# A change to a kernel

A Trainium2 kernel in raw Bass. Each change is traced through the code before it is run; then its result is given, and at the end why.

## The inputs

The reference program's inputs, by name, type and shape:

~~~text
L0_attn_x: float32 [2, 2048, 512]
L0_attn_norm_scale: float32 [512]
L0_attn_in_proj_w: float32 [512, 2312]
L0_attn_conv_weight: float32 [4, 1024]
L0_attn_conv_bias: float32 [1024]
L0_attn_A_log: float32 [8]
L0_attn_dt_bias: float32 [8]
L0_attn_D: float32 [1024]
L0_attn_out_proj_w: float32 [1024, 512]
L0_ffn_router_w: float32 [64, 512]
L0_ffn_router_bias: float32 [64]
L0_ffn_gate_w: float32 [64, 128, 512]
L0_ffn_up_w: float32 [64, 128, 512]
L0_ffn_down_w: float32 [64, 512, 128]
L0_ffn_sh_gate_w: float32 [2, 512, 512]
L0_ffn_sh_up_w: float32 [2, 512, 512]
L0_ffn_sh_down_w: float32 [2, 512, 512]
~~~

## The kernel

This version passes the check below. Parts that the changes do not touch are left out, as marked.

~~~python
from contextlib import ExitStack
import concourse.bass as bass
from concourse import mybir
ALU = mybir.AluOpType
ACT = mybir.ActivationFunctionType
F32 = mybir.dt.float32
F32R = mybir.dt.float32r
BF16 = mybir.dt.bfloat16
U32 = mybir.dt.uint32
AX_X = mybir.AxisListType.X
P = 128
BATCH, SEQ, D = 2, 2048, 512
T = BATCH * SEQ
# ... lines 14 to 16 left out
ROW = D + 2 * K + 1
R_WEIGHT, R_SLOT, R_TOKEN = D, D + K, D + 2 * K
FS = 1024
CF = FS // P
TILES = T // P
LN_EPS, RMS_EPS = 1e-5, 1e-6
BR = 512
NR = T // BR
TR = BR // P
BS = 256
NS = T // BS
TS = BS // P
UN = CF // 2
POS = 3 * UN
XB = 3
PIECE = 2048
SHW = 2 * KD * FS + CF * D
PIECES = SHW // PIECE
PAIRS = E // 2
EU = 3
EY = 5
EW = KD * 2 * F + D
PAIR_UNIT = (NR + 1) * UN + 3
LATE = NR + 1 + XB
HALF = T + P
CLEARS = 6
HR = 3
FROM_MEMORY = range(2, 12)
OWN = ["late_loaded", "x_stored", "added", "merged", "merged_near", "slots_cleared", "acc_cleared", "last_read"] + [
    f"rows_sent{u}" for u in range(HR)]
DI, NH, DS, CONV = 1024, 8, 128, 4
HP = DI // NH
CI = DI // P
BM = 256
NM = T // BM
TM = BM // P
XM = 3
LO_AT = 32
CR = LO_AT + NH
PROJ = 2 * DI + NH + 2 * DS
SPLIT_COL = NH + 6 * P
IN_WIDTHS = [NH] + [2 * P] * ((PROJ - NH) // (2 * P))
SHARED_AT = 2 * 4 * SHW
HS_AT = SHARED_AT + 8384
ROUTED_AT = HS_AT + 41792
LINE = 256
def is_(n, value):
    return isinstance(n, int) and n == value
def wait(engine, sem, value):
    if not is_(value, 0):
        engine.wait_ge(sem, value)
def wait_apart(c, ne, *waits):
    waits = [(sem, value if isinstance(value, int) else ne.to_reg(value)) for sem, value in waits if not is_(value, 0)]
    ne.wait_ge(c.built, c.BUILT)
    for sem, value in waits:
# ... lines 72 to 74 left out
class Region:
    def __init__(self, nc, tag, first):
        self.nc, self.tag, self.next = nc, tag, first
    def __call__(self, name, shape, dt=F32, like=None, past=0):
# ... lines 79 to 81 left out
        if like is not None:
            self.next += (like + past - self.next) % LINE
        at = self.next
        self.next += (size + 31) // 32 * 32
        return self.nc.alloc_sbuf_tensor_at(f"{self.tag}_{name}", shape, dt, offset=at)
# ... lines 87 to 98 left out
def make_constants(nc, c, pool):
    built = c.built
    g = nc.gpsimd
    g.memset(c.ones[:], 1.0).then_inc(built, 1)
# ... lines 103 to 107 left out
    g.memset(c.picks[:], 0.0).then_inc(built, 1)
# ... lines 109 to 113 left out
    g.affine_select(out=c.upto[:], in_=c.ones[:], compare_op=ALU.is_ge, fill=0.0, base=0,
                    pattern=[[1, P]], channel_multiplier=-1).then_inc(built, 1)
    g.affine_select(out=c.before[:], in_=c.ones[:], compare_op=ALU.is_ge, fill=0.0, base=-1,
# ... lines 117 to 119 left out
    g.affine_select(out=c.picks[:], in_=c.picks[:], compare_op=ALU.not_equal, fill=1.0, base=0,
# ... lines 121 to 124 left out
    g.affine_select(out=c.picks[:], in_=c.picks[:], compare_op=ALU.not_equal, fill=1.0, base=-LO_AT,
# ... lines 126 to 132 left out
    g.tensor_copy(c.ones_bf[:], c.ones[:]).then_inc(built, 1)
# ... lines 134 to 136 left out
def ffn(nc, tag, c, sems, src, acc, xg, turned, shw, routw, routb, ew, first_token, clear_slots, merge_all, prior=None):
# ... lines 138 to 146 left out
    with ExitStack() as ctx:
# ... lines 148 to 150 left out
        f.follow, f.sems = None, {}
        def sem(name):
            f.sems[name] = sems(name)
            return f.sems[name]
        sb = Region(nc, tag, c.first_byte)
        w_hi, w_lo = sb("w_hi", [P, SHW], F32R), sb("w_lo", [P, SHW], F32R)
        w_at, gap = c.first_byte, LINE - 64
        sb = Region(nc, tag, c.first_byte + SHARED_AT)
        hts_hi, hts_lo = [None, None], [None, None]
        hts_hi[0], hts_lo[0] = sb("hts_hi0", [P, KD, BS], F32R, w_at, gap), sb("hts_lo0", [P, KD, BS], F32R, w_at, gap)
        sb = Region(nc, tag, c.first_byte + HS_AT)
# ... lines 162 to 188 left out
        rows = [ex(f"rows{u}", [P, ROW]) for u in range(EU)]
# ... lines 190 to 222 left out
        rows_loaded, w_loaded = [sem(f"rows_loaded{u}") for u in range(EU)], [sem(f"w_loaded{u}") for u in range(EU)]
# ... lines 224 to 226 left out
        added, merged, merged_near, last_read = sem("added"), sem("merged"), sem("merged_near"), sem("last_read")
# ... lines 228 to 259 left out
        pair_added, block_added, n = {}, {}, 0
# ... lines 261 to 270 left out
        block_added[NS - 2] = ALL_ADDED + 32
        def sync(sp):
# ... lines 273 to 277 left out
            def load_pair(q):
                u = q % EU
                if q < EU:
                    for v in range(HR):
                        sp.wait_ge(rows_sent[v], 16 * TR * K * len(range(v, NR, HR)))
                    sp.wait_ge(routed, 1)
                    sp.wait_ge(acc_cleared, 16 * CLEARS)
                else:
                    sp.wait_ge(xt_full, q - EU + 1)
                    sp.wait_ge(weight_ready, q - EU + 1)
                sp.dma_start(rows[u][:], xg_q[q]).then_inc(rows_loaded[u], 16)
                if q >= EU:
                    sp.wait_ge(y_full, q - EU + 1)
                sp.dma_start(w[u][:], ew[q]).then_inc(w_loaded[u], 16)
# ... lines 292 to 298 left out
            def load_turned(b):
                for v in range(2):
                    sp.wait_ge(turned_stored[v], 32 * (KD // 2) * stored(b // 2))
                sp.wait_ge(up_full, (b - 1) * UN)
# ... lines 303 to 313 left out
            def load_router():
                sp.dma_start(r_raw, routw.rearrange("p (k e) -> p k e", k=KD)).then_inc(small_loaded, 16)
                sp.dma_start(rbias[:], routb.to_broadcast([P, E])).then_inc(small_loaded, 16)
# ... lines 317 to 331 left out
            def program():
# ... lines 333 to 345 left out
                for b in range(NS):
                    if b + 1 < NR:
# ... lines 348 to 351 left out
                    if b < NR:
                        store_turned(b, 0)
                    if 1 <= b <= NR + 1:
                        sp.wait_ge(acc_ready, b * TS)
                        sp.dma_start(acc_s[b - 1], xs[:, (b - 1) % XB, :, :]).then_inc(x_stored, 16)
                    if b < NR:
                        for k in range(1, KD):
                            store_turned(b, k)
                    if b + 1 in FROM_MEMORY:
                        load_turned(b + 1)
                    for g in range(b * POS, (b + 1) * POS):
                        q = begins(g)
                        if q and q - 1 + EU < PAIRS:
                            load_pair(q - 1 + EU)
                        if g == b * POS + 6 and b + 2 < LATE:
                            load_xs(b + 2)
                        if g == b * POS + 6 and b == NR + 1:
                            for q in range(EU):
                                load_pair(q)
                if f.follow:
                    f.follow.sp.early()
                for j in range(TS):
                    sp.wait_ge(acc_ready, (NS - 1) * TS + j + 1)
                    sp.dma_start(acc_s[NS - 1][:, j, :], xs[:, (NS - 1) % XB, j, :]).then_inc(x_stored, 16)
                sp.wait_ge(x_stored, 16 * (NR + 1 + TS))
            part = Names()
            part.early, part.program = early, program
            return part
        def gpsimd(pool):
            g_ = nc.gpsimd
            def inv_std(r):
                for at, n in [(0, TS), (TS, TS)] if r == 0 else [(r * TR, TR)]:
                    pool.wait_ge(var_ready, norms(at))
                    g_.tensor_tensor(rstd[:, at:at + n], var_eps[:, at:at + n], c.neg_half[:, 0:n],
                                     ALU.pow).then_inc(rstd_ready, 1)
            def send_rows(r, first, count):
                if first == 0:
                    wait_apart(c, g_, (slots_cleared, 16 if clear_slots else 0), (slot_ready, r + 1))
                for at in range(first, first + count):
                    j = at // K
                    g_.indirect_dma_start(
                        out=xg, out_offset=bass.IndirectOffsetOnAxis(ap=slot_now[r % HR][:, at:at + 1], axis=0),
                        in_=hr[r % HR][:, j, :], in_offset=None, bounds_check=SLOTS - 1,
                        oob_is_err=False).then_inc(rows_sent[r % HR], 16)
            def clear_acc(i):
                first = (NR + 1) * BS
                n = (2 * HALF - first) // (CLEARS * P)
                at = first + i * n * P
                pool.dma_start(acc[at:at + n * P, :].rearrange("(p a) d -> p a d", p=P),
                               zeros[:, 0:D].unsqueeze(1).to_broadcast([P, n, D])).then_inc(acc_cleared, 16)
            def add_block(b, before):
                pool.wait_ge(acc_ready, (b + 1) * TS)
                if before:
                    pool.wait_ge(added, before)
                pool.dma_start(acc_s[b], xs[:, b % XB, :, :], accum_op=ALU.add).then_inc(added, 16)
            def add_pair(q, before):
                wait_apart(c, g_, (y_ready, q + 1), (row_no_ready, q + 1), (added, before))
                g_.indirect_dma_start(
                    out=acc, out_offset=bass.IndirectOffsetOnAxis(ap=row_no[:, q:q + 1], axis=0),
                    in_=y[q % EY][:], in_offset=None, bounds_check=2 * HALF - 1, oob_is_err=True,
                    compute_op=ALU.add).then_inc(added, 16)
            def merge(first, rows, done):
                pool.dma_start(acc[first:first + rows, :], acc[HALF + first:HALF + first + rows, :], accum_op=ALU.add,
                               max_dma_last_dim=8192).then_inc(done, 16)
            def early():
                inv_std(0)
            def program():
# ... lines 419 to 422 left out
                if clear_slots:
                    n = SLOTS // P
                    pool.wait_ge(w_lo_done, PIECES)
                    pool.dma_start(xg.rearrange("(p a) d -> p (a d)", p=P).rearrange("p (n m) -> p n m", n=n),
                                   zeros[:, :].unsqueeze(1).to_broadcast([P, n, ROW])).then_inc(slots_cleared, 16)
                inv_std(1)
                for b in range(1, NR + 2):
                    for u in range(UN):
                        for half, full in enumerate((gate_full, up_full)):
                            n = 2 * u + half
                            if u < UN // 2 and 2 <= b:
                                pool.wait_ge(full, b * UN + u + 1)
                                send_rows(b - 2, TR * K // 2 + 2 * n, 2)
                            if u >= UN // 2 and b <= NR:
                                pool.wait_ge(full, b * UN + u + 1)
                                send_rows(b - 1, 2 * (n - UN), 2)
                        if u == UN // 2 - 1 and b + 1 < NR:
                            inv_std(b + 1)
                    if b <= CLEARS:
                        clear_acc(b - 1)
                pool.wait_ge(acc_cleared, 16 * CLEARS)
                pool.wait_ge(x_stored, 16 * (NR + 1))
                before, freed = 0, None
                for g in range(NS * POS):
                    b, q = sends_block(g), begins(g)
                    if b is not None:
                        add_block(b, before)
                        before, freed = block_added[b], b + XB
# ... lines 451 to 457 left out
                pool.wait_ge(added, ALL_ADDED)
                if f.follow:
                    f.follow.pool.first()
                add_block(NS - 3, ALL_ADDED)
                pool.wait_ge(hs_mid, own(NS - 1) * TS)
                last = xs[:, (NS - 1) % XB, :, :]
                pool.dma_start(last, acc_s[NS - 1], accum_op=ALU.add).then_inc(last_read, 16)
                if merge_all:
                    merge((NS - 2) * BS, BS, merged_near)
                    pool.wait_ge(last_read, 16)
                    pool.dma_start(last, odd_s[NS - 1], accum_op=ALU.add).then_inc(last_read, 16)
                    for i in range(NR - 2):
                        merge(i * BR, BR, merged)
                    pool.wait_ge(added, block_added[NS - 3])
                    merge((NR - 2) * BR, BR, merged)
                    pool.wait_ge(merged_near, 16)
                add_block(NS - 2, ALL_ADDED)
                if f.follow:
                    f.follow.pool.early()
                pool.wait_ge(added, block_added[NS - 2])
                if merge_all:
                    pool.wait_ge(merged, 16 * (NR - 1))
            part = Names()
            part.early, part.program = early, program
            return part
        def scalar(act):
            a = nc.scalar
            def split(o):
# ... lines 486 to 489 left out
                a.activation(w_hi[:, i * PIECE:(i + 1) * PIECE], stage[slot_of[o]], ACT.Copy).then_inc(w_hi_done, 1)
            def normed(b):
# ... lines 492 to 499 left out
                for j in range(TS):
                    at = b * TS + j
                    a.activation(hs[:, j, :], rows_of[:, j, :], ACT.Identity,
                                 bias=neg_mean[:, at:at + 1]).then_inc(hs_mid, 1)
                for j in range(TS):
                    at = b * TS + j
                    act.wait_ge(hs_mid, own(b) * TS - TS + j + 1)
                    a.activation(hs[:, j, :], hs[:, j, :], ACT.Identity,
                                 scale=rstd[:, at:at + 1]).then_inc(hs_ready, 1)
            def turned_s(b, half):
                act.wait_ge(ts_full, 2 * own(b) - 1 + half)
                a.activation(hts_hi[b % 2][:, 2 * half:2 * half + 2, :], turned_in(b, half)[:, :, :], ACT.Copy).then_inc(hts_hi_ready, 1)
# ... lines 512 to 516 left out
            def product_hi(i):
# ... lines 518 to 520 left out
                a.activation(act_hi[:, i % 2, :, :], prod[:, i % 2, :, :], ACT.Copy).then_inc(act_hi_ready, 1)
            def turned_r(r, k):
# ... lines 523 to 528 left out
                a.activation(htr_hi[:, k % 2, :], p_x0[:], ACT.Copy).then_inc(htr_hi_ready, 1)
            def turn_logits(r):
# ... lines 531 to 534 left out
                a.activation(logit_t[:], p_x1[:], ACT.Copy).then_inc(logit_t_ready, 1)
# ... lines 536 to 538 left out
            def rows_out(q):
                act.wait_ge(xt_full, q + 1)
                a.activation(xt[:, q % 2, :, :], p_x0[:, :].rearrange("p (k t) -> p k t", k=KD), ACT.Copy).then_inc(xt_ready, 1)
# ... lines 542 to 546 left out
            def expert_out(q):
                act.wait_ge(y_full, q + 1)
                if q >= EY:
                    act.wait_ge(added, pair_added[q - EY])
                a.activation(y[q % EY][:], p_x2[:], ACT.Copy).then_inc(y_ready, 1)
# ... lines 552 to 571 left out
            def program():
# ... lines 573 to 581 left out
                a.activation(r_both[:, :, 0, :], r_view, ACT.Copy).then_inc(r_split, 1)
# ... lines 583 to 619 left out
        def tensor(pe):
# ... lines 621 to 653 left out
            def down(i):
                b, u = divmod(i, UN)
                pe.wait_ge(act_ready, i + 1)
                if b == 0 and u % 2 == 0:
                    pe.wait_ge(w_lo_done, order.index(UN + u // 2) + 1)
# ... lines 659 to 703 left out
            def turn_rows(q):
                pe.wait_ge(rows_loaded[q % EU], 16 * (q // EU + 1))
# ... lines 706 to 710 left out
            def expert_gate_up(q):
                pe.wait_ge(xt_ready, q + 1)
                pe.wait_ge(w_loaded[q % EU], 16 * (q // EU + 1))
# ... lines 714 to 797 left out
        def vector(dve):
            v = nc.vector
            steps = [0]
            def link(ins):
                steps[0] += 1
                ins.then_inc(dve_step, 1)
                dve.wait_ge(dve_step, steps[0])
# ... lines 805 to 828 left out
            def norm_apply(r):
# ... lines 830 to 832 left out
                for j in range(TR):
                    at = r * TR + j
# ... lines 835 to 879 left out
            def assign_weights(r):
# ... lines 881 to 886 left out
                v.tensor_tensor(hr[u][:, :, R_WEIGHT:R_WEIGHT + K], weight[:],
                                wsum[:].unsqueeze(2).to_broadcast([P, TR, K]), ALU.mult).then_inc(slot_ready, 1)
# ... lines 889 to 903 left out
            def finish(b):
                dve.wait_ge(down_done, (b + 1) * UN)
# ... lines 906 to 911 left out
            def know(q):
                u = q % EU
                token = rows[u][:, R_TOKEN:R_TOKEN + 1]
                dve.wait_ge(rows_loaded[u], 16 * (q // EU + 1))
# ... lines 916 to 955 left out
            def program():
# ... lines 957 to 969 left out
                for b in range(NS):
                    for u in range(UN):
                        i, g = b * UN + u, b * POS + 3 * u
                        routes, turns = b < NR, b + 1 < NS and b + 1 not in FROM_MEMORY
                        if routes and u == 0 and b > 0:
                            norm_apply(b)
                        if u == 0 and 1 <= b <= NR:
                            assign_slots(b - 1)
                        if u == 1 and 1 <= b <= NR:
                            assign_weights(b - 1)
                            if b == NR:
# ... lines 981 to 1001 left out
                        if b + 1 < NR and u == 1:
# ... lines 1003 to 1010 left out
                        if f.follow and b == NS - 1:
                            f.follow.dve.early(u)
                finish(NS - 1)
# ... lines 1014 to 1016 left out
        f.sp, f.pool, f.act, f.pe, f.dve = (
            sync(nc.sync), gpsimd(nc.gpsimd), scalar(nc.scalar), tensor(nc.tensor), vector(nc.vector))
        f.up_full, f.down_done, f.acc_ready, f.added, f.ts_full, f.act_hi_ready, f.y_full = (
            up_full, down_done, acc_ready, added, ts_full, act_hi_ready, y_full)
        f.TURNED = 2 * own(NS - 1)
        f.BEFORE_LAST_ADDED, f.ALL_ADDED = block_added[NS - 2], ALL_ADDED
        return f
def mamba(nc, c, s, src, dst, ins, prior):
# ... lines 1025 to 1033 left out
    SLOT_OF = [0, 1, 2, 3, 0, 1, 2, 3, 2, 0, 1, 0, 1, 0]
# ... lines 1035 to 1039 left out
    J_DT, J_C, J_B, J_TOK, J_CUM = 0, 1, 2, 3, 6
# ... lines 1041 to 1043 left out
    RING = [job for job in range(JOBS) if job not in IN_X + IN_Y]
    with ExitStack() as ctx:
        def ps(name, shape, dt=F32):
            return ctx.enter_context(nc.psum_tensor(f"m_{name}", shape, dt))
        def sem(name):
            return s(f"m_{name}")
        sb = Region(nc, "m", c.first_byte + ROUTED_AT)
        w_at, gap = c.first_byte, LINE - 64
        wi_a = (sb("wi_a_hi", [P, KD, SPLIT_COL - NH], F32R, w_at), sb("wi_a_lo", [P, KD, SPLIT_COL - NH], F32R, w_at))
        w_dt = sb("w_dt", [P, KD, CR], F32R)
        h, bt = sb("h", [P, TM, D]), sb("bt", [P, BM])
        ht_hi, ht_lo = sb("ht_hi", [P, KD, BM], F32R, w_at, gap), sb("ht_lo", [P, KD, BM], F32R, w_at, gap)
        sb.next += (w_at - sb.next) % LINE
        both, x = Region(nc, "m", sb.next), [None] * XM
        stage = [sb("stage0", [P, KD * 2 * P]), sb("stage1", [P, KD * 2 * P])]
        y_hi, y_lo = [both("y_hi0", [P, CI, P], F32R)], [both("y_lo0", [P, CI, P], F32R)]
        nscale, convw, convb, dskip = sb("nscale", [P, KD]), sb("convw", [P, CI, CONV]), sb("convb", [P, CI]), sb("dskip", [P, CI])
        dtb, a_neg = sb("dtb", [P, NH]), sb("a_neg", [P, NH])
# ... lines 1062 to 1080 stand in the diff
        wi_b_hi = sb("wi_b_hi", [P, B_PIECES, KD, 2 * P], F32R)
        wo_hi = sb("wo_hi", [P, CI, D], F32R)
        both = Region(nc, "m", sb.next)
        gate = sb("gate", [P, CI, BM])
# ... lines 1085 to 1088 left out
        xt = sb("xt", [P, CI, BM])
        sb = Region(nc, "m", c.first_byte + SHARED_AT)
        both = Region(nc, "m", sb.next)
        ssm = sb("ssm", [P, CI, HALO + BM])
        stage += [both("stage2", [P, KD * 2 * P]), both("stage3", [P, KD * 2 * P])]
        sb = Region(nc, "m", c.first_byte + HS_AT)
        x[2], x[1] = sb("x2", [P, TM, D]), sb("x1", [P, TM, D])
        cdec_both = sb("cdec", [P, TM, NH, P])
        decay_both = sb("decay", [P, TM, NH, P])
        cdec, decay = [cdec_both[:, j, :, :] for j in range(TM)], [decay_both[:, j, :, :] for j in range(TM)]
# ... lines 1099 to 1104 stand in the diff
            if first < SPLIT_COL:
                return [part[:, :, first - NH:first - NH + n] for part in wi_a]
            i, at = divmod(first - SPLIT_COL, 2 * P)
            return [part[:, i, :, at:at + n] for part in wi_b]
        p_x, p_y, p_cr, p_ab = (ps(name, [P, 2, 512]) for name in ("p_x", "p_y", "p_cr", "p_ab"))
# ... lines 1110 to 1115 left out
        wide = lambda t: t[:, :, :].rearrange("p b (h q) -> p (b h) q", q=BM)
        HH = NH // 2
# ... lines 1118 to 1121 left out
        x_loaded, x_stored = [sem(f"x_loaded{u}") for u in range(XM)], [sem(f"x_stored{u}") for u in range(XM)]
        x_added, odd_loaded = [sem(f"x_added{u}") for u in range(XM)], sem("odd_loaded")
        var_ready, inv_ready, h_ready = sem("var_ready"), sem("inv_ready"), sem("h_ready")
        t_full, ht_hi_ready, ht_ready = sem("t_full"), sem("ht_hi_ready"), sem("ht_ready")
        ab_full, ab_free, cb_full, cb_ready = sem("ab_full"), sem("ab_free"), sem("cb_full"), sem("cb_ready")
        nabs_ready, soft_ready, la_ready = sem("nabs_ready"), sem("soft_ready"), sem("la_ready")
        soft_exp = sem("soft_exp")
        pick_ready, cum_t_ready, cum_hi_ready, cum_lo_ready = (
            sem("pick_ready"), sem("cum_t_ready"), sem("cum_hi_ready"), sem("cum_lo_ready"))
        to_end_ready, ends_ready, etot_ready = sem("to_end_ready"), sem("ends_ready"), sem("etot_ready")
        cr_full, cdec_exp, cdec_ready = sem("cr_full"), sem("cdec_exp"), sem("cdec_ready")
        diff_ready, decay_exp, decay_ready = sem("diff_ready"), sem("decay_exp"), sem("decay_ready")
        tap_ready, conv_ready, halo_ready, xt_ready, gate_ready = (
# ... lines 1135 to 1141 left out
        def piece(i):
            at = stage[SLOT_OF[i]]
            if i < IN_PIECES:
                first, n = sum(IN_WIDTHS[:i]), IN_WIDTHS[i]
                hi, lo = wi(first, n)
                return ins["winp"][:, KD * first:KD * (first + n)], KD * n, [
                    (at[:, k * n:(k + 1) * n], hi[:, k, :], lo[:, k, :], nscale[:, k:k + 1]) for k in range(KD)]
            cols = slice((i - IN_PIECES) * OUTC, (i - IN_PIECES + 1) * OUTC)
            return ins["wout"][:, cols], OUTC, [(at[:, 0:OUTC], flat(wo_hi)[:, cols], flat(wo_lo)[:, cols], None)]
# ... lines 1151 to 1153 left out
        def sync(sp):
            def load_piece(i):
                if i == 2:
                    sp.wait_ge(prior.up_full, (NS - 1) * UN)
# ... lines 1158 to 1161 left out
            def early():
# ... lines 1163 to 1166 left out
                sp.dma_start(dtb[:], ins["dtb"].to_broadcast([P, NH])).then_inc(small_loaded, 16)
                sp.dma_start(a_neg[:], ins["alog"].to_broadcast([P, NH])).then_inc(small_loaded, 16)
                for i in range(STAGES):
                    load_piece(i)
                sp.wait_ge(prior.added, prior.ALL_ADDED)
# ... lines 1172 to 1175 left out
            def program():
# ... lines 1177 to 1179 left out
                sp.wait_ge(prior.added, prior.BEFORE_LAST_ADDED)
                for n in range(NM):
# ... lines 1182 to 1187 left out
                    if n == NM - 2:
                        sp.wait_ge(cleared, CLEARED)
                        phase.follow.sp.early()
# ... lines 1191 to 1195 left out
        def gpsimd(pool):
# ... lines 1197 to 1213 left out
            def block_(n):
                def decay_state(j):
                    pool.wait_ge(etot_ready, n * TM + j + 1)
                    pool.wait_ge(state_ready, n * TM + j + 1)
                    g.tensor_tensor(state_dec[:], state[:], etot[:, j, :].unsqueeze(2).to_broadcast([P, NH, HP]),
                                    ALU.mult).then_inc(state_dec_ready, 1)
                def decay_inputs(j):
# ... lines 1221 to 1223 left out
                    g.tensor_tensor(xs[:], xdt[j][:], to_end[:, j, :].unsqueeze(2).to_broadcast([P, NH, HP]),
                                    ALU.mult).then_inc(xs_ready, 1)
                decay_state(0)
                for i in range(2):
                    pool.wait_ge(cdec_exp, n * 2 + i + 1)
                    part = cdec_both[:, :, i * HH:(i + 1) * HH, :]
                    g.tensor_tensor(part, part, ct[:, :].rearrange("p (j t) -> p j t", j=TM).unsqueeze(2).to_broadcast(
# ... lines 1231 to 1233 left out
                if not is_(n, NM - 1):
                    inv_std(n + 1)
                else:
                    phase.follow.pool.early()
                decay_inputs(0)
                if not is_(n, NM - 1):
# ... lines 1240 to 1255 left out
        def scalar(act):
            a = nc.scalar
            def split(i):
                act.wait_ge(piece_loaded[SLOT_OF[i]], 16 * uses(i))
                for at, hi, _, scale in piece(i)[2]:
                    ins_ = a.activation(hi, at, ACT.Identity if scale is not None else ACT.Copy,
                                        **({"scale": scale} if scale is not None else {}))
                ins_.then_inc(w_hi_done, 1)
            def turned(n):
                for r in range(2):
                    act.wait_ge(t_full, n * 2 + r + 1)
                    a.activation(ht_hi[:, 2 * r:2 * r + 2, :], p_cr[:, r, :].rearrange("p (k t) -> p k t", k=2),
                                 ACT.Copy).then_inc(ht_hi_ready, 1)
            def copy_job(n, job, out, rows=P):
                act.wait_ge(ab_full, n * JOBS + job + 1)
                cols = out.free_size()
                part = ab_of(job)[0:rows, 0:cols]
                a.activation(out, part if len(out.shape) == 2 else part.rearrange("p (j q) -> p j q", j=out.shape[1]),
# ... lines 1274 to 1280 stand in the diff
            def tokens_out(n):
                wait(act, s_full, n * TM)
                copy_job(n, J_TOK, tok[:, :])
            def softplus(n):
                act.wait_ge(nabs_ready, n + 1)
                a.activation(nabs[:], nabs[:], ACT.Exp).then_inc(soft_exp, 1)
                act.wait_ge(soft_exp, n + 1)
                a.activation(nabs[:], nabs[:], ACT.Ln, bias=c.ones[:, 0:1]).then_inc(soft_ready, 1)
            def block_(n):
                def ssm_job(m):
# ... lines 1291 to 1294 left out
                    a.activation(xt[:, m, :], ab_of(J_SSM[m])[:, 0:BM], ACT.Identity,
                                 bias=convb[:, m:m + 1], scale=convw[:, m, HALO:CONV]).then_inc(tap_ready, 1)
                    a.activation(ssm[:, m, HALO:], ab_of(J_SSM[m])[:, 0:BM], ACT.Copy).then_inc(ab_free, 1)
                    if is_(n, 0) and UPFRONT + m < N_PIECES:
# ... lines 1299 to 1304 left out
                a.activation(cum_t[:], ab_of(J_CUM)[0:NH, BM:2 * BM], ACT.Copy).then_inc(cum_t_ready, 1)
                copy_job(n, J_CUM, cum[:, :, :, :].rearrange("p a j h -> p (a j h)"))
                act.wait_ge(cum_t_ready, n + 1)
                wait(act, cr_full, n * TM)
                a.activation(cum_rows[0:NH, :], cum_t[:], ACT.Copy).then_inc(cum_hi_ready, 1)
# ... lines 1310 to 1315 left out
                def carried(i):
                    wait_apart(c, a, (cr_full, n * 2 + i + 1), (y_full, n * TM))
                    for j in range(TM):
                        bias = {"bias": c.cut[:, n:n + 1]} if j == 0 else {}
                        ins_ = a.activation(cdec[j][:, i * HH:(i + 1) * HH, :], wide(p_cr)[:, :, j * P:(j + 1) * P],
# ... lines 1321 to 1330 left out
                def gate_job(m):
                    if m == 0:
                        wait(act, out_full, n * TM)
                    copy_job(n, J_GATE[m], gate[:, m, :])
# ... lines 1335 to 1351 left out
                if is_(n, NM - 1):
                    act.wait_ge(cleared, CLEARED)
                    phase.follow.act.early(0)
                act.wait_ge(ab_free, n * JOBS + J_GATE[7] + 1)
                a.activation(gate[:], gate[:], ACT.Silu).then_inc(gate_ready, 1)
                if not is_(n, NM - 1):
                    turned(n + 1)
                    head(n + 1)
                else:
                    phase.follow.act.early(1)
                for j in range(TM):
# ... lines 1363 to 1368 left out
                    a.activation(y_hi[j][:], xt[:, :, j * P:(j + 1) * P], ACT.Copy).then_inc(y_hi_ready, 1)
                    if more:
                        softplus(n + 1)
                if is_(n, NM - 1):
                    phase.follow.act.early(2)
            def early(u):
                if u == 0:
                    act.wait_ge(small_loaded, 96)
                    a.activation(a_neg[:], a_neg[:], ACT.Exp).then_inc(a_exp, 1)
                    a.activation(w_dt[:, :, NH:LO_AT], c.ones[:, 0:LO_AT - NH].unsqueeze(1).to_broadcast([P, KD, LO_AT - NH]),
                                 ACT.Copy, scale=0.0).then_inc(gap_set, 1)
# ... lines 1380 to 1389 left out
                    split(6)
                    split(7)
                if u == 3:
# ... lines 1393 to 1401 stand in the diff
                head(0)
                tokens_out(0)
                softplus(0)
                act.wait_ge(prior.down_done, NS * UN)
                act.wait_ge(prior.added, prior.BEFORE_LAST_ADDED)
# ... lines 1407 to 1411 left out
        def tensor(pe):
# ... lines 1413 to 1417 left out
            def turn(n):
                pe.wait_ge(h_ready, n * TM + TM)
                wait(pe, diff_ready, n * (TM * NH))
                for k in range(KD):
                    for j in range(TM):
                        mm = t.matmul(p_cr[:, k // 2, (k % 2) * BM + j * P:(k % 2) * BM + (j + 1) * P],
# ... lines 1424 to 1427 left out
            def ab(n, job):
# ... lines 1429 to 1432 left out
                else:
                    at = RING.index(job)
                    before = n * JOBS + RING[at - 2] - (JOBS if at < 2 else 0)
# ... lines 1436 to 1438 left out
            def project_dt(n):
                if is_(n, 0):
                    pe.wait_ge(w_lo_done, 1)
                    pe.wait_ge(gap_set, 1)
                out = ab(n, J_DT)[0:CR, 0:BM]
# ... lines 1444 to 1448 left out
            def project(n, job, col):
                if is_(n, 0):
                    pe.wait_ge(w_lo_done, (col - NH) // (2 * P) + 2)
                out = ab(n, job)[:, 0:BM]
# ... lines 1453 to 1456 left out
                mm.then_inc(ab_full, 1)
            def to_tokens(n):
                pe.wait_ge(ab_free, n * JOBS + J_B + 1)
# ... lines 1460 to 1466 stand in the diff
                mm.then_inc(ab_full, 1)
            def cumulate(n):
                pe.wait_ge(la_ready, n + 1)
# ... lines 1470 to 1478 stand in the diff
                    pe.wait_ge(prior.acc_ready, NS * TS)
                wait(pe, y_read, n * TM)
                for j in range(TM):
# ... lines 1482 to 1484 left out
            def spread(n, i):
                if i == 0:
                    pe.wait_ge(state_ready, n * TM + 1)
                    pe.wait_ge(pick_ready, 1)
                    pe.wait_ge(cum_lo_ready, n + 1)
                else:
# ... lines 1491 to 1497 stand in the diff
                pe.wait_ge(xt_ready, n * 2 + 2)
                if j == 0:
                    wait(pe, out_ready, n * TM)
# ... lines 1501 to 1509 left out
            def y_product(n, j):
# ... lines 1511 to 1518 left out
                for hd in range(NH):
                    out = heads(p_y)[:, hd, :]
                    t.matmul(out, xdt[j][:, hd, :], decay[j][:, hd, :], start=True, stop=False)
                    mm = t.matmul(out, state[:, hd, :], cdec[j][:, hd, :], start=False, stop=True)
                mm.then_inc(y_full, 1)
            def state_product(n, j):
                pe.wait_ge(xs_ready, n * TM + j + 1)
                if is_(n, NM - 1) and j == 0:
# ... lines 1527 to 1531 left out
                for b in range(2):
                    mm = t.matmul(p_cr[:, b, :], btok[:, j, :],
# ... lines 1534 to 1536 left out
            def out_product(n, j):
                pe.wait_ge(y_ready, n * TM + j + 1)
                if is_(n, 0):
# ... lines 1540 to 1551 left out
            def block_(n):
# ... lines 1553 to 1558 left out
                if not is_(n, 0):
# ... lines 1560 to 1570 left out
                if not is_(n, NM - 1):
# ... lines 1572 to 1575 left out
                if not is_(n, NM - 1):
# ... lines 1577 to 1580 left out
                else:
                    pe.wait_ge(cleared, CLEARED)
                    phase.follow.pe.early(0)
                    y_product(n, 1)
                    phase.follow.pe.early(1)
# ... lines 1586 to 1598 left out
        def vector(dve):
            v = nc.vector
            steps = [0]
            def link(ins):
                steps[0] += 1
                ins.then_inc(dve_step, 1)
                dve.wait_ge(dve_step, steps[0])
# ... lines 1606 to 1651 left out
            def time_steps(n):
# ... lines 1653 to 1655 left out
                v.scalar_tensor_tensor(nabs[:], dtv[:], -1.0, dtv[:], ALU.mult, ALU.min).then_inc(nabs_ready, 1)
# ... lines 1657 to 1670 left out
            def mask_cb(n):
                dve.wait_ge(cb_full, n + 1)
                v.tensor_tensor(cb[:], p_y[:, 0, 0:TM * P].rearrange("p (j t) -> p j t", j=TM),
                                c.upto[:].unsqueeze(1).to_broadcast([P, TM, P]), ALU.mult).then_inc(cb_ready, 1)
            def differences(n, i):
                dve.wait_ge(cdec_exp, n * 2 + i + 1)
                dve.wait_ge(y_full, n * TM)
                for at in range(HH):
                    hd = i * HH + at
                    for j in range(TM):
                        v.tensor_scalar(decay[j][:, hd, :], wide(p_cr)[:, at, j * P:(j + 1) * P], cum[:, 0, j, hd:hd + 1],
                                        0.0, ALU.subtract, ALU.min).then_inc(diff_ready, 1)
            def by_cb(n, j):
                dve.wait_ge(cb_ready, n + 1)
                dve.wait_ge(decay_exp, n * 2 + 2)
                v.tensor_tensor(decay[j][:], decay[j][:], cb[:, j, :].unsqueeze(1).to_broadcast([P, NH, P]),
                                ALU.mult).then_inc(decay_ready, 1)
            def convolve(n, m):
                dve.wait_ge(ab_free, n * JOBS + J_SSM[m] + 1)
                for i in range(HALO):
                    ins_ = v.scalar_tensor_tensor(xt[:, m, :], ssm[:, m, i:i + BM], convw[:, m, i:i + 1],
                                                  xt[:, m, :], ALU.mult, ALU.add)
                    if i < HALO - 1:
                        link(ins_)
                ins_.then_inc(conv_ready, 1)
                if is_(n, 0) and UPFRONT + m < N_PIECES:
                    split(UPFRONT + m)
            def times_dt(n, j):
                dve.wait_ge(xtr_full, n * TM + j + 1)
                if is_(n, 0):
# ... lines 1701 to 1704 left out
                for part in parts:
                    ins_ = v.tensor_tensor(xdt[j][:, part, :], heads(p_x)[:, part, :],
                                           dt[:, j, part].unsqueeze(2).to_broadcast([P, NH // len(parts), HP]), ALU.mult)
# ... lines 1708 to 1726 left out
            def add_state(n, j):
                dve.wait_ge(s_full, n * TM + j + 1)
                dve.wait_ge(state_dec_ready, n * TM + j + 1)
                v.tensor_tensor(state[:], state_dec[:], heads(p_cr), ALU.add).then_inc(state_ready, 1)
# ... lines 1731 to 1754 left out
            def program():
                dve.wait_ge(prior.down_done, NS * UN)
                dve.wait_ge(prior.act_hi_ready, NS * UN)
# ... lines 1758 to 1763 stand in the diff
                    more = n + 1 < NM
                    if n > 0:
                        add_out(n - 1, 0)
# ... lines 1767 to 1783 left out
                    if more:
                        dve.wait_ge(conv_ready, n * CI + CI)
                        v.tensor_scalar(ssm[:, :, 0:HALO], ssm[:, :, BM:BM + HALO], c.keep[:, n + 1:n + 2], None,
                                        ALU.mult).then_inc(halo_ready, 1)
                        norm_apply(n + 1)
                    else:
                        dve.wait_ge(cleared, CLEARED)
                        phase.follow.dve.early(0)
# ... lines 1792 to 1803 left out
                    else:
                        add_state(n, 0)
                        phase.follow.dve.early(1)
# ... lines 1807 to 1816 left out
                    else:
                        phase.follow.dve.early(2)
# ... lines 1819 to 1823 left out
        phase.sp, phase.pool, phase.act, phase.pe, phase.dve = (
            sync(nc.sync), gpsimd(nc.gpsimd), scalar(nc.scalar), tensor(nc.tensor), vector(nc.vector))
# ... lines 1826 to 1830 left out
def build(nc, ins, out):
    with ExitStack() as ctx:
        def sb(name, shape, dt=F32):
            return ctx.enter_context(nc.sbuf_tensor(name, shape, dt))
        c = Names()
        c.ones, c.ident, c.upto = sb("ones", [P, P]), sb("ident", [P, P]), sb("upto", [P, P])
        c.before, c.ones_bf = sb("before", [P, P], BF16), sb("ones_bf", [P, P], BF16)
# ... lines 1838 to 1841 left out
        c.picks = sb("picks", [P, NH])
        c.first_byte = (nc.sbuf_base + 31) // 32 * 32
        after_ffn = nc.dram_tensor("after_ffn", (2 * HALF, D), F32).ap()
        after_mamba = nc.dram_tensor("after_mamba", (T, D), F32).ap()
        turned = nc.dram_tensor("turned_rows", (NS, P, 2, KD * BS), F32).ap()
# ... lines 1847 to 1850 left out
        with Phase(nc) as s:
# ... lines 1852 to 1854 left out
            second = state_space.follow = ffn(nc, "b", c, lambda name: own.get(name, first.sems[name]), after_mamba, out,
# ... lines 1856 to 1912 left out
def kernel(**inputs):
# ... lines 1914 to 1918 left out
    ins = {name[3:]: nc.dram_tensor(name, a.shape, mybir.dt.from_np(a.dtype), kind="ExternalInput").ap()
# ... lines 1920 to 1924 left out
~~~

## The check

Each version is built for the chip and then run in the instruction-level simulator with its race detector on. The run must end, and the outputs must be finite and agree with the reference within bounds. A version can fail by a data race, a semaphore race, a deadlock, NaN or inf, wrong values, a read of memory that it has not written, or a refusal by the build. The simulator fills memory that was never written with NaN and refuses most reads of bytes that still belong to an earlier tile. The race detector takes semaphore waits and drains, with what follows from them, as order. Queue order serves between TensorE's matmuls and transposes, except in the row-tile case below; on another engine it does not order a compute instruction's write after an earlier compute instruction's read, whatever the distance. It also counts as data races, when nothing orders them, two engines on one PSUM bank and 32-partition quadrant, reads included; two matmuls from different row tiles of one tiling mode into one bank and quadrant; and two Pool instructions in which different Q7 cores both read or both write the same 16 partitions, the cores being counted from each operand's start partition. A wait on an engine's compute instruction covers its earlier compute instructions. Most reads of SBUF or PSUM bytes last written under another tensor's name are refused, padding included.

## Change 1, to the kernel above

~~~diff
--- before.py
+++ after.py
@@ -1062,19 +1062,19 @@
         assert sb.next <= prior.pairs_end
         x[0], ct = sb("x0", [P, TM, D]), sb("ct", [P, BM])
         early = sb.next
-        dtt = sb("dtt", [CR, BM])
+        dtt = sb("dtt", [P, BM])
         cum_t = Region(nc, "m", early)("cum_t", [NH, BM])
         tok = sb("tok", [P, TM * P + TM * NH])
         btok = tok[:, 0:TM * P].rearrange("p (j n) -> p j n", j=TM)
         dtraw = tok[:, TM * P:]
-        dtv, nabs, dt, la = sb("dtv", [P, TM, NH]), sb("nabs", [P, TM, NH]), sb("dt", [P, TM, NH]), sb("la", [P, TM, NH])
+        dtv, nabs, dt = sb("dtv", [P, TM, NH]), sb("nabs", [P, TM, NH]), sb("dt", [P, TM, NH])
         stats, mv = sb("stats", [P, TM, 6]), sb("mv", [P, TM, 2])
         var2, inv2 = sb("var2", [P, 2, TM]), sb("inv2", [P, 2, TM])
         one_inv, mean_inv = sb("one_inv", [P, TM]), sb("mean_inv", [P, TM])
-        cum_rows = sb("cum_rows", [CR, BM], F32R)
+        cum_rows = sb("cum_rows", [P, BM], F32R)
         cb = sb("cb", [P, TM, P])
         cum = sb("cum", [P, 2, TM, NH])
-        pick = sb("pick", [CR, NH], F32R)
+        pick = sb("pick", [P, NH], F32R)
         to_end, etot = sb("to_end", [P, TM, NH]), sb("etot", [P, TM, NH])
         state_dec = sb("state_dec", [P, NH, HP])
         sb = Region(nc, "m", c.first_byte)
@@ -1099,6 +1099,9 @@
         xdt_both = sb("xdt", [P, TM, NH, HP])
         xdt = [xdt_both[:, j, :, :] for j in range(TM)]
         xs, state = sb("xs", [P, NH, HP]), sb("state", [P, NH, HP])
+        la_wide = sb("la", [P, (TM - 1) * NH + P])
+        la = la_wide[:, 0:TM * NH].rearrange("p (j h) -> p j h", j=TM)
+        assert sb.next <= c.first_byte + ROUTED_AT
         def wi(first, n):
             if first == DT0:
                 return w_dt[:, :, 0:NH], w_dt[:, :, LO_AT:CR]
@@ -1274,7 +1277,7 @@
                              ACT.Copy).then_inc(ab_free, 1)
             def head(n):
                 wait(act, cum_lo_ready, n)
-                copy_job(n, J_DT, dtt[:, :], CR)
+                copy_job(n, J_DT, dtt[0:CR, :], CR)
                 wait(act, cdec_ready, n * TM)
                 copy_job(n, J_C, ct[:, :])
                 copy_job(n, J_B, bt[:, :])
@@ -1393,9 +1396,10 @@
                     turned(0)
                     freed(2)
                     split(8)
-                    a.activation(cum_rows[:].rearrange("p (j t) -> p j t", j=TM),
-                                 c.ones[0:CR, :].unsqueeze(1).to_broadcast([CR, TM, P]), ACT.Copy, scale=0.0)
-                    a.activation(pick[:], c.picks[0:CR, :], ACT.Copy).then_inc(pick_ready, 1)
+                    for rows in (dtt, cum_rows):
+                        a.activation(rows[:].rearrange("p (j t) -> p j t", j=TM),
+                                     c.ones[:, :].unsqueeze(1).to_broadcast([P, TM, P]), ACT.Copy, scale=0.0)
+                    a.activation(pick[:], c.picks[:, :], ACT.Copy).then_inc(pick_ready, 1)
             def freed(u):
                 act.wait_ge(prior.up_full, (NS - 1) * UN + u + 1)
             def program():
@@ -1460,7 +1464,7 @@
                 out = ab(n, J_TOK)
                 for j in range(TM):
                     at = TM * P + j * NH
-                    t.matmul(out[:, at:at + NH], dtt[:, j * P:(j + 1) * P], c.picks[0:CR, :], start=True, stop=True)
+                    t.matmul(out[:, at:at + NH], dtt[:, j * P:(j + 1) * P], c.picks[:, :], start=True, stop=True)
                 for j in range(TM):
                     mm = t.matmul(out[:, j * P:(j + 1) * P], bt[:, j * P:(j + 1) * P], c.ident[:],
                                   is_transpose=True, start=True, stop=True)
@@ -1470,9 +1474,10 @@
                 out = ab(n, J_CUM)
                 for i, m in enumerate((c.upto, c.ones)):
                     t.matmul(out[:, i * TM * NH:(i + 1) * TM * NH], m[:],
-                             la[:, :, :].rearrange("p j h -> p (j h)"), start=True, stop=True)
+                             la_wide[:, 0:TM * NH], start=True, stop=True)
                 for j in range(TM):
-                    mm = t.matmul(out[0:NH, BM + j * P:BM + (j + 1) * P], la[:, j, :], c.upto[:], start=True, stop=True)
+                    mm = t.matmul(out[:, BM + j * P:BM + (j + 1) * P], la_wide[:, j * NH:j * NH + P], c.upto[:],
+                                  start=True, stop=True)
                 mm.then_inc(ab_full, 1)
             def b_by_c(n):
                 if n == 0:
@@ -1491,7 +1496,7 @@
                     pe.wait_ge(diff_ready, (n * 2 + i) * NH)
                 for at in range(HH):
                     hd = i * HH + at
-                    mm = t.matmul(wide(p_cr)[:, at, :], pick[:, hd:hd + 1].to_broadcast([CR, P]),
+                    mm = t.matmul(wide(p_cr)[:, at, :], pick[:, hd:hd + 1].to_broadcast([P, P]),
                                   cum_rows[:, :], start=True, stop=True)
                 mm.then_inc(cr_full, 1)
             def x_to_tokens(n, j):
@@ -1758,6 +1763,7 @@
                 dve.wait_ge(w_lo_done, UPFRONT)
                 v.memset(state[:], 0.0).then_inc(state_ready, 1)
                 v.memset(ssm[:, :, 0:HALO], 0.0).then_inc(halo_ready, 1)
+                link(v.memset(la_wide[:, TM * NH:], 0.0))
                 time_steps(0)
                 decay_steps(0)
                 for n in range(NM):
~~~

### Trace

1. The hunks in order.
 - Layout: `dtt`, `cum_rows` and `pick` grow from CR to P partitions, and `la` leaves the routed region.
 - HS region: `la_wide` of [P, (TM-1)*NH+P] is added after `state`, `la` becomes a view of its first TM*NH columns, and an assert is added.
 - `head`: the copy goes to `dtt[0:CR, :]`.
 - ScalarE `early`, u == 3: zeroes `dtt` as well as `cum_rows`, now on 128 partitions, and copies `pick` from all of `c.picks`.
 - `to_tokens`: contraction over 128 rows.
 - `cumulate`: reads `la_wide`, and its last matmuls write 128 output partitions instead of 8.
 - `spread`: the `pick` broadcast becomes [P, P].
 - VectorE `program`: a linked memset of `la_wide[:, TM*NH:]`.

2. Constants: NH = 8, LO_AT = 32, CR = 40, BM = 256, TM = 2, P = 128. The width of `la_wide` is 1*8+128 = 136 floats, 544 bytes per partition, a multiple of 32.

3. Does the assert hold? The HS region in bytes: `x2` and `x1` are 2*512*4 = 4096 each, 8192 together. `cdec`, `decay` and `xdt` are 2*8*128*4 = 8192 each, 24576. `xs` and `state` are 8*128*4 = 4096 each, 8192. The sum is 40960, and 544 more make 41504. ROUTED_AT - HS_AT is 41792, so 288 bytes remain. The routed region itself shrinks by the 64 bytes of the old `la`, and the widened tensors keep their bytes per partition.

4. Are all bytes of `la_wide` written before PE reads them? `decay_steps` writes columns 0..15 through `la`; its body is left out, but `la` is still a [P, TM, NH] view under the one name. The memset covers 16..135. The slices in `cumulate` are 0..127 for j = 0 and 8..135 for j = 1, both in bounds. The memset precedes `time_steps(0)` and `decay_steps(0)` on VectorE. `pe.wait_ge(la_ready, n + 1)` waits for VectorE's later instruction and so covers the memset, and `link` has VectorE itself wait for it. Nothing in `mamba` writes the tail again, so it is still zero at the `cumulate` of the middle and last blocks.

5. Are the new matmul values right? For j = 0 the stationary columns are la of half 0, la of half 1, then zeros, so output rows 0..7 are the wanted sums, rows 8..15 are sums of the other half, and the rest are zero. For j = 1, rows 0..7 are half 1 and the rest zero. The reader takes `ab_of(J_CUM)[0:NH, BM:2 * BM]`, rows 0..7 only. The other copy, into `cum`, takes 2*2*8 = 32 columns, below 256. The extra rows are never used.

6. Can the wider PSUM output collide? Columns 256..511 lie in the bank of the job's `out`, one 2 KiB bank. The two matmuls before them already write all 128 partitions of that bank, since `m[:]` has 128 columns. No quadrant is newly entered, and ScalarE reads only after `ab_full`. Each matmul is start and stop in one, so the clearing of has_written bits over the bank, which the Trainium skill's PSUM page describes, loses no partial sum.

7. Does the contraction over 128 rows see unwritten or wrong rows? `cum_rows` is zeroed on all 128 partitions; afterwards the printed write puts rows 0..7 in, and the low part belongs at 32..39. `pick` is a whole copy of `c.picks`, which is memset first. Rows 40..127 contribute zero times a finite number. `spread` waits `pick_ready`, whose increment is on the activation after both zeroing ones, so it covers them.

8. `dtt` shares its bytes with `cum_t`, from `Region(nc, "m", early)`. Does `to_tokens` then read bytes last written as `cum_t`? `cum_t` is [NH, BM], partitions 0..7. `head(n)` rewrites `dtt[0:CR, :]`, partitions 0..39, before `to_tokens(n)`. Partitions 40..127 were last written under `dtt` by the zeroing. So every row read carries the right name. `pe.wait_ge(ab_free, n * JOBS + J_B + 1)` waits for ScalarE's copy of J_B in `head`, which follows the `dtt` copy and the zeroing on that engine, so both are covered.

9. Two ScalarE writes now meet on `dtt[0:40]`: the zeroing in `early(3)` and the copy in `head(0)`. At n = 0 the waits on `cum_lo_ready` and `cdec_ready` vanish, leaving `ab_full` >= 1. Is the pair ordered? The Trainium skill gives ScalarE a strict FIFO, so the copy cannot overtake the zeroing in effect. A path through semaphores would be the last `product_hi`, `act_ready`, the last `down`, then the projection. `freed(2)` itself waits only for the third up product. The places of `early(3)` and of the projection are in left-out lines, so the path cannot be read off. The stated rule names a write after an earlier read; here neither access is a read. This stays the weakest place.

10. Does the earlier zeroing hit live data of the preceding phase? It sits in the loop that also zeroes `cum_rows`, after `freed(2)` and `split(8)`, about 2.5 KiB apart in one region. `head(0)` follows in the same queue without a wait on `prior.down_done` printed before it. The tensors of `ffn` under those bytes are left out.

11. Is the new place of `la` free? The memset follows VectorE's waits on `prior.down_done` = NS*UN and `prior.act_hi_ready` = NS*UN, beside the memset of the adjoining `state`. At the end the follower's VectorE work starts after `cleared`, and the last `cumulate` feeds the decay chain of that block. The preceding tensors there are left out; nothing printed contradicts the placement.

12. Operands: the activations write fp32 and F32R SBUF tensors from an fp32 broadcast of matching [P, TM, P] shape, with a scale of 0.0 on finite ones. The stationary operands have 128 columns and the moving ones 16, 8, 128 or 256. F32R still meets F32R in `spread`, and all contractions use the whole row span, so no row-tile clash is added.

13. Weighing: sizes, values, names and the new reads close. The riskiest new access is the read of `dtt` rows 40..127 in `to_tokens`, closed by the zeroing in `early` and the wait on `ab_free`. A data race on the two writes of `dtt` is the leftover possibility. The forecast is a pass.

Verdict before the run: it passes the check (chance of passing: 73 in 100).

### Result

The version failed with a data race.

~~~text
RaceCondition: Single-core race (core 0)
WRITE(m_dtt_135) without proper synchronization with prior op WRITE(m_dtt_135) which is Activation instruction #356, but this WRITE is only synchronized with Activation instructions through #351.
Prior Instruction I-3987 : ACT Activation out=[dt.float32@m_dtt_135_set:[[256, 128], [1, 256]]] in=[dt.float32@ones_set:[[128, 128], [0, 2], [1, 128]], 0, 0, 0] func=ActivationFunctionType.Copy 
Current Instruction I-3991 : ACT Activation wait:S[m_ab_full]>=1 out=[dt.float32@m_dtt_135_set:[[256, 40], [1, 256]]] in=[dt.float32@m_p_ab_set:[[1024, 40], [1, 256]], 0, 1, 0] func=ActivationFunctionType.Copy  update:S[m_ab_free]++1
~~~

## Trying a fix

Step 9 found it: #356 is the zeroing of `dtt`, I-3991 the copy in `head(0)`. Its `ab_full` >= 1 orders ScalarE only through #351. A repair needs a completion wait between them; `pick_ready` follows both zeroings. Rows 0..39 cannot simply be skipped, since 32..39 share a quadrant.

~~~diff
--- before.py
+++ after.py
@@ -1404,4 +1404,5 @@
                 act.wait_ge(prior.up_full, (NS - 1) * UN + u + 1)
             def program():
+                act.wait_ge(pick_ready, 1)
                 head(0)
                 tokens_out(0)
~~~

The increment of `pick_ready` sits on the activation after both zeroings, so the wait orders the copy behind them, and the first write of `cum_rows` too. The producer is earlier in the same queue, so no deadlock arises, and PE already waits for the same count. What remains is a hidden fault: the new place of `la_wide` over left-out tensors of `ffn`, or the follower's writes there. That weighs moderately. Chance of passing: 80 in 100.

The patched version passed the check.

The pass confirms that the one wait orders the two writes of `dtt`; the patched version was not run on a chip. It removes the reported race and keeps the whole change. It waits also for the `cum_rows` zeroing and the `pick` copy. No other printed place needs mending.

## Why change 1 failed

The deciding rule is the check's: semaphore waits and drains count as order, and queue order serves between TensorE instructions, except across row tiles. The message shows that it does not serve between these two ScalarE writes. Before the change `dtt` was not zeroed at all, so the copy in `head(0)` was its first write and needed no such wait. For the chip, the Trainium skill's PSUM page calls the ScalarE queue strict FIFO, and its VectorE page measures same-engine reads after writes, with no semaphore between them, as stale. Two writes are a different case, so whether a chip would go wrong here is not settled.

The trace in hindsight. Step 9 found the exact pair and let it go. It wrote "so the copy cannot overtake the zeroing in effect" and "here neither access is a read". The check takes semaphore waits and drains as order, and its sentence on a write after an earlier read does not exempt two writes. The printed code gave reason to expect the gap: the zeroing had no `then_inc`, and the only increment printed between it and `head(0)` is that of `pick_ready`, which `spread` waits for on TensorE and ScalarE did not. The places of `early(3)` and of the projection are in left-out lines, so it is the message that settles that no other path existed. The patched version adds that wait. The same kernel writes `act.wait_ge(hs_mid, own(b) * TS - TS + j + 1)` between two ScalarE instructions on one tile.

Step 8 is right for the reader: the `ab_free` wait covers both earlier ScalarE writes for TensorE, but it does not order the two writes against each other. The zeroing of `cum_rows` in step 7 has no such hole: before it writes `cum_rows[0:NH, :]`, ScalarE waits for `cum_t_ready` >= n + 1, which its own later copy into `cum_t` raises, and that wait covers the earlier zeroing. Step 13 then ranked the right fault as a leftover.

To carry over. When a change adds a write to a buffer that the same engine, other than TensorE, later overwrites, look for a drain between the two, or for a semaphore raised by that write, or by a later compute instruction of that engine, which the second write waits on directly or through a chain; queue order alone does not satisfy this check.
